# A change to a kernel

A Trainium2 kernel in Tile for eight cores. Each change is traced through the code before it is run; then its result is given, and at the end why.

## The inputs

From the reference program:

~~~python
kernel_name = 'mk_adaln_d1_jaxref_r4_4d9074'
~~~

The reference program's inputs, by name, type and shape, before any split over the cores:

~~~text
L0_attn_x: bfloat16 [4, 1024, 256]
L0_attn_Wq: bfloat16 [256, 256]
L0_attn_Wv: bfloat16 [256, 256]
L0_attn_Wo: bfloat16 [256, 256]
L0_attn_Wg: bfloat16 [256, 256]
L0_attn_beta: bfloat16 [16]
L0_attn_ln_gamma: bfloat16 [256]
L0_attn_ln_beta: bfloat16 [256]
L0_ffn_Wg: bfloat16 [256, 8]
L0_ffn_bg: bfloat16 [8]
L0_ffn_W1: bfloat16 [8, 256, 1024]
L0_ffn_b1: bfloat16 [8, 1024]
L0_ffn_W2: bfloat16 [8, 1024, 256]
L0_ffn_b2: bfloat16 [8, 256]
L0_c: bfloat16 [4, 256]
L0_wmod: bfloat16 [256, 1536]
~~~

## The kernel

This version passes the check below. Parts that the changes do not touch are left out, as marked.

~~~python
import numpy as np
import concourse.bass as bass
from concourse import mybir
from concourse.kernels.custom_comms.operand import get_peer_info
from concourse.libnrt import PhysicalAddress, logical_to_physical_core_id
BF = mybir.dt.bfloat16
F32 = mybir.dt.float32
I32 = mybir.dt.int32
U32 = mybir.dt.uint32
I16 = mybir.dt.int16
ALU = mybir.AluOpType
ACT = mybir.ActivationFunctionType
AX = mybir.AxisListType
D = 256
NT = 4
E = 8
FF = 1024
N0 = 160
NR = N0 - 128
BS = 64
NOV = 3
NBX = 12
W = E * N0
BIG = 512.0
CAP = 1229.0
GROUPS = [list(range(8))]
PIECES = ((0,), (1,), (2,), (3,))
def _rank_pa(arm, r):
    phys = logical_to_physical_core_id(arm.logical - arm.logical % 8 + r, arm.node_id_4)
    return PhysicalAddress.from_phys(phys, node_id=arm.node_id_4)
def input_shard_spec():
    return {
        "L0_attn_x": (("core_a", "core_b"), None, None),
        "L0_c": (("core_a", "core_b"), None),
    }
# ... lines 36 to 59 left out
def kernel(tc, ins, outs):
    nc = tc.nc
    V, S, G, T = nc.vector, nc.scalar, nc.gpsimd, nc.tensor
# ... lines 63 to 69 left out
    with ExitStack() as st:
        cp = st.enter_context(tc.tile_pool(name="const", bufs=1))
        wp = st.enter_context(tc.tile_pool(name="work", bufs=4))
        sta = ExitStack()
        ap = sta.enter_context(tc.tile_pool(name="att", bufs=1))
        ps = sta.enter_context(tc.tile_pool(name="ps", bufs=5, space=bass.MemoryType.PSUM))
        pwarm = sta.enter_context(tc.tile_pool(name="pwarm", bufs=1, space=bass.MemoryType.PSUM))
        psm = sta.enter_context(tc.tile_pool(name="psm", bufs=1, space=bass.MemoryType.PSUM))
        cnt_i = [0]
        cur = [cp]
        def sb(shape, dt=F32, name=None, pool=None):
            pool = pool or cur[0]
            cnt_i[0] += 1
            return pool.tile(shape, dt, name=(name or "t") + str(cnt_i[0]))
        def pst(shape, dt=F32):
            cnt_i[0] += 1
            return ps.tile(shape, dt, tag="g", name="g" + str(cnt_i[0]))
        warm = sb([128, 1], F32, "warm")
        V.memset(warm[:], 0.0)
        S.activation(out=warm[:], in_=warm[:], func=ACT.Gelu_apprx_tanh)
# ... lines 90 to 93 left out
        wz_ps = pwarm.tile([128, 512], F32, name="wz_ps")
        def fill(n):
            for _ in range(n):
                T.matmul(wz_ps[:], lhsT=wz[:, 0:128], rhs=wz[:], start=True, stop=True)
# ... lines 98 to 103 left out
        x_own = sb([128, NT, D], BF, "xo")
        nc.sync.dma_start(out=x_own[:], in_=x_in[0, bass.ds(half * 512, 512), :].rearrange("(i p) d -> p i d", p=128))
        base = sb([128, 768], BF, "base")
        nc.sync.dma_start(out=base[:], in_=base_d[:, :])
# ... lines 108 to 123 left out
        G.memset(onesf[:], 1.0)
        mhalf = sb([128, NT], F32, "mh")
        G.memset(mhalf[:], -0.5)
        hs = sb([16, 16, 16], F32, "hs")
        hsi = sb([16, 16, 16], I32, "hsi")
        G.iota(hsi[:], [[1, 16], [0, 16]], base=0, channel_multiplier=-1)
        G.tensor_scalar(out=hs[:], in0=hsi[:], scalar1=0.0, scalar2=None, op0=ALU.is_equal)
        sel16 = hs[:].rearrange("h a b -> h (a b)")
        gbcol = sb([128, 2, 2], BF, "gb")
        nc.sync.dma_start(out=gbcol[:, 0, :], in_=ins["L0_attn_ln_gamma"].rearrange("(k p) -> p k", p=128))
        nc.sync.dma_start(out=gbcol[:, 1, :], in_=ins["L0_attn_ln_beta"].rearrange("(k p) -> p k", p=128))
        core = sb([128, 192], F32, "core")
        nc.sync.dma_start(out=core[:], in_=core_d[bass.ds(pid, 1), :, :].rearrange("o p f -> (o p) f"))
        small = core[:, 160:192]
        wr = sb([128, 2, E], BF, "wr")
# ... lines 139 to 145 left out
        nc.sync.dma_start(out=b2[:], in_=ins["L0_ffn_b2"][:, :])
        w1 = sb([128, E, 2, FF], BF, "w1")
        w2 = sb([128, E, 8, D], BF, "w2")
        def wload(e):
            nc.sync.dma_start(out=w1[:, e], in_=ins["L0_ffn_W1"][e].rearrange("(k p) f -> p k f", p=128))
            nc.sync.dma_start(out=w2[:, e], in_=ins["L0_ffn_W2"][e].rearrange("(k p) f -> p k f", p=128))
        for e in range(4):
            wload(e)
        iota = sb([128, N0 + BS], I16, "iota")
        G.iota(iota[:], [[1, N0 + BS]], base=int(BIG), channel_multiplier=0)
        onecol = sb([128, 1], BF, "onec")
        G.memset(onecol[:], 1.0 / 256)
        def rstd_of(var_ap, n, floor=False):
            ve = sb([128, n], F32, "ve")
            if floor:
                V.tensor_scalar(out=ve[:], in0=var_ap, scalar1=0.0, scalar2=1e-5, op0=ALU.max, op1=ALU.add)
            else:
                V.tensor_scalar(out=ve[:], in0=var_ap, scalar1=1e-5, scalar2=None, op0=ALU.add)
            r = sb([128, n], F32, "rs")
            G.tensor_tensor(out=r[:], in0=ve[:], in1=mhalf[:, 0:n], op=ALU.pow)
            return r
        def rstd_ms(e2, m, n):
            msq = sb([128, n], F32, "msq")
            V.tensor_tensor(out=msq[:], in0=m, in1=m, op=ALU.mult)
            var = sb([128, n], F32, "var")
            V.tensor_tensor(out=var[:], in0=e2, in1=msq[:], op=ALU.subtract)
            return rstd_of(var[:], n, True)
        def tanh(out, in_, scale):
            S.activation(out=out, in_=in_, func=ACT.Tanh, scale=scale)
        cur[0] = ap
        ET = mybir.EngineType
        man = st.enter_context(ExitStack())
        man.enter_context(tc.manual_schedule(engines={ET.DVE, ET.Activation, ET.Pool, ET.PE}))
        def affine(out, in_, a_, b_, eng=V):
            eng.tensor_scalar(out=out, in0=in_, scalar1=a_, scalar2=b_, op0=ALU.mult, op1=ALU.add)
        lam16 = sb([16, 1], F32, "l16")
        tanh(lam16[:], bet16[:], 0.5)
        tcol = sb([128, 2], F32, "tc")
        tanh(tcol[:], ccol[:], 0.5)
        affine(lam16[:], lam16[:], 0.5, 0.5)
        s2 = sb([128, 2], F32, "s2")
        V.scalar_tensor_tensor(out=s2[:], in0=tcol[:], scalar=1.0, in1=ccol[:], op0=ALU.add, op1=ALU.mult)
        pwr = sb([16, 512], BF, "pwr")
        V.memset(pwr[:, 511:512], 1.0)
        V.tensor_tensor_scan(out=pwr[:, 0:511][:, ::-1], data0=lam16[:].to_broadcast([16, 511]), data1=onesf[0:16, 1:512], initial=1.0, op0=ALU.mult, op1=ALU.mult)
        xps = sb([128, 2, NT], F32, "xps")
        junk = sb([128, D], F32, "junk")
        def psums(i):
            S.activation(out=junk[:], in_=x_prev[:, i, :], func=ACT.Copy, scale=1.0 / 256, accum_out=xps[:, 0, i : i + 1])
            S.activation(out=junk[:], in_=x_prev[:, i, :], func=ACT.Square, scale=1.0 / 16, accum_out=xps[:, 1, i : i + 1])
        fill(9)
        psums(0)
        stt = sb([128, NT, 6], F32, "st")
        mv = sb([128, NT, 2], F32, "mv")
        r1 = {}
        for h_ in range(2):
            for i in (2 * h_, 2 * h_ + 1):
                V.bn_stats(out=stt[:, i, :], in_=x_own[:, i, :])
            for i in (2 * h_, 2 * h_ + 1):
                V.bn_aggr(out=mv[:, i, :], in_=stt[:, i, :])
            r1[h_] = rstd_of(mv[:, 2 * h_ : 2 * h_ + 2, 1], 2)
        psums(1)
        sc = sb([128, 2], BF, "sc")
        S.activation(out=sc[:], in_=s2[:], func=ACT.Copy, scale=0.5)
        wt_ps = psm.tile([128, NT, 16], BF, name="wt_ps", tag="sm2")
# ... lines 211 to 213 left out
        wt = sb([128, 3, NT, 16], BF, "wt")
        S.copy(out=wt[:, 0], in_=wt_ps[:])
        psums(3)
        mcol = sb([128, 12], F32, "mcol", cp)
        mc_ps = psm.tile([128, 32], F32, name="mc_ps", tag="sm")
        for j in range(2):
            T.matmul(mc_ps[:, 12 + j : 13 + j], lhsT=sel16[:, j * 128 : (j + 1) * 128], rhs=lam16[:], start=True, stop=True)
        fill(2)
        def modmm(mc_ps, blks):
            for blk in blks:
                for k in range(2):
                    T.matmul(mc_ps[:, blk : blk + 1], lhsT=wmod[:, k, blk * 128 : (blk + 1) * 128], rhs=sc[:, k : k + 1], start=(k == 0), stop=(k == 1))
        modmm(mc_ps, range(0, 6))
        for i in range(NT):
            T.matmul(mc_ps[:, 16:32], lhsT=ones, rhs=wt[:, 0, i, :], start=(i == 0), stop=(i == NT - 1))
        V.tensor_copy(out=mcol[:, 0:6], in_=mc_ps[:, 0:6])
        V.tensor_scalar(out=mcol[:, 2:4], in0=mcol[:, 2:4], scalar1=1.0, scalar2=None, op0=ALU.add)
        sa, ca1 = mcol[:, 0:2], mcol[:, 2:4]
        sbt, cb1 = mcol[:, 6:8], mcol[:, 8:10]
        wT = {}
        wtp = {}
        def wtrans(nm):
            wT[nm] = sb([128, 2, D], BF, nm + "T")
            wtp[nm] = pst([128, 2, D], BF)
            for k in range(2):
                for m in range(2):
                    T.transpose(wtp[nm][:, k, m * 128 : (m + 1) * 128], wnat[nm][:, m, k * 128 : (k + 1) * 128], ident)
        def wevac(nm, eng=S):
            if eng is S:
                S.copy(out=wT[nm][:], in_=wtp[nm][:])
            else:
                V.tensor_copy(out=wT[nm][:], in_=wtp[nm][:])
# ... lines 246 to 252 left out
        S.copy(out=lamc[:], in_=mc_ps[:, 12:14])
# ... lines 254 to 257 left out
        xn = sb([128, NT, D], BF, "xn")
        def norm(xs_, i, out, r, nm, eng):
            if eng is V:
                V.tensor_scalar(out=out[:, i, :], in0=xs_[:, i, :], scalar1=r, scalar2=nm, op0=ALU.mult, op1=ALU.add)
            else:
                S.activation(out=out[:, i, :], in_=xs_[:, i, :], func=ACT.Identity, scale=r, bias=nm)
        def nmr1(h_):
            t = slice(2 * h_, 2 * h_ + 2)
            V.scalar_tensor_tensor(out=nmr[:, t], in0=mv[:, t, 0], scalar=-1.0, in1=r1[h_][:], op0=ALU.mult, op1=ALU.mult)
        def norm1(i, eng):
            norm(x_own, i, xn, r1[i // 2][:, i % 2 : i % 2 + 1], nmr[:, i : i + 1], eng)
        msq = sb([128, NT], F32, "msq")
        V.tensor_tensor(out=msq[:], in0=xps[:, 0, :], in1=xps[:, 0, :], op=ALU.mult)
        nmr1(0)
        varp = sb([128, NT], F32, "varp")
        V.tensor_tensor(out=varp[:], in0=xps[:, 1, :], in1=msq[:], op=ALU.subtract)
# ... lines 274 to 284 left out
        S.activation(out=hT[:, 0, :], in_=tps[0][:], func=ACT.Identity, scale=ca1[:, 0:1], bias=sa[:, 0:1])
        fill(2)
        V.tensor_tensor(out=wt[:, 1], in0=wt_ps[:], in1=rp[:].unsqueeze(2).to_broadcast([128, NT, 16]), op=ALU.mult)
        V.tensor_tensor(out=wt[:, 2], in0=wt[:, 1], in1=xps[:, 0, :].unsqueeze(2).to_broadcast([128, NT, 16]), op=ALU.mult)
        V.tensor_scalar(out=hT[:, 1, :], in0=tps[1][:], scalar1=ca1[:, 1:2], scalar2=sa[:, 1:2], op0=ALU.mult, op1=ALU.add)
        hp_ps = psm.tile([128, 32], F32, name="hp_ps", tag="sm2")
        for k in range(2):
            for i in range(NT):
                T.matmul(hp_ps[:, k * 16 : (k + 1) * 16], lhsT=x_prev[:, i, k * 128 : (k + 1) * 128], rhs=wt[:, 1, i, :], start=(k + i == 0), stop=False, skip_group_check=True)
        for k in range(2):
            for i in range(NT):
                T.matmul(hp_ps[:, k * 16 : (k + 1) * 16], lhsT=mones[:], rhs=wt[:, 2, i, :], start=False, stop=(i == NT - 1), skip_group_check=True)
        hp = sb([128, 2, 16], BF, "hp")
        for k in range(2):
            V.scalar_tensor_tensor(out=hp[:, k, :], in0=hp_ps[:, k * 16 : (k + 1) * 16], scalar=ca1[:, k : k + 1], in1=saw[:, k, :], op0=ALU.mult, op1=ALU.add)
        def proj(nm, j):
            o = pst([128, 512])
            for k in range(2):
                T.matmul(o[:], lhsT=wT[nm][:, k, j * 128 : (j + 1) * 128], rhs=hT[:, k, :], start=(k == 0), stop=(k == 1))
            return o
        wevac("Wg")
        wevac("Wq")
        v_ps = [proj("Wv", 0)]
        cv_ps = psm.tile([128, 2, 16], F32, name="cv_ps", tag="sm")
# ... lines 309 to 316 left out
        gac = sb([128, 3, 2], F32, "gac")
        G.tensor_scalar(out=gac[:, 0, :], in0=mcol[:, 4:6], scalar1=0.0, scalar2=2.0, op0=ALU.is_ge, op1=ALU.mult)
        G.tensor_scalar(out=gac[:, 0, :], in0=gac[:, 0, :], scalar1=-1.0, scalar2=None, op0=ALU.add)
        G.tensor_tensor(out=gac[:, 1, :], in0=gac[:, 0, :], in1=mcol[:, 4:6], op=ALU.mult)
        G.tensor_scalar(out=gac[:, 1, :], in0=gac[:, 1, :], scalar1=0.25, scalar2=0.5, op0=ALU.max, op1=ALU.mult)
        G.tensor_tensor(out=gac[:, 2, :], in0=gac[:, 0, :], in1=gac[:, 1, :], op=ALU.mult)
        wos = sb([128, 2, D], BF, "wos")
        gbf = sb([128, 2, 2], F32, "gbf")
        G.tensor_copy(out=gbf[:], in_=gbcol[:])
        scb = sb([128, 2, 128], BF, "scb")
        G.tensor_copy(out=scb[:], in_=sc[:].unsqueeze(2).to_broadcast([128, 2, 128]))
        for m in range(2):
            G.tensor_scalar(out=wos[:, m, :], in0=wnat["Wo"][:, m, :], scalar1=gac[:, 2, m : m + 1], scalar2=None, op0=ALU.mult)
        state = sb([128, 2, 512], BF, "state")
        y = sb([128, 2, 512], BF, "y")
# ... lines 332 to 335 left out
        def scan(j):
            V.tensor_tensor_scan(out=state[:, j, :], data0=lamc[:, j : j + 1].to_broadcast([128, 512]), data1=v_ps[j][:], initial=carry[:, j : j + 1], op0=ALU.mult, op1=ALU.add)
        scan(0)
        scan(1)
        mc2_ps = psm.tile([128, 12], F32, name="mc2_ps", tag="sm")
        g_ps = [proj("Wg", 0)]
        q_ps = [proj("Wq", 0)]
        tanh(th[:, 0, :], g_ps[0][:], 0.5)
        S.copy(out=gsb[:], in_=g_ps[0][:])
        G.tensor_tensor(out=th[:, 0, :], in0=th[:, 0, :], in1=gsb[:], op=ALU.mult)
        G.tensor_tensor(out=gate[:, 0, :], in0=th[:, 0, :], in1=gsb[:], op=ALU.add)
        S.copy(out=qs[:, 0, :], in_=q_ps[0][:])
        q_ps.append(proj("Wq", 1))
        modmm(mc2_ps, range(6, 10))
        g_ps.append(proj("Wg", 1))
        S.copy(out=qs[:, 1, :], in_=q_ps[1][:])
        tanh(th[:, 1, :], g_ps[1][:], 0.5)
        for j in range(2):
            V.tensor_tensor(out=y[:, j, :], in0=state[:, j, :], in1=qs[:, j, :], op=ALU.mult)
        V.scalar_tensor_tensor(out=gate[:, 1, :], in0=th[:, 1, :], scalar=1.0, in1=g_ps[1][:], op0=ALU.add, op1=ALU.mult)
        z = sb([128, 2, 512], BF, "z")
        yc2 = sb([128, 2, 512], BF, "yc2")
        wogb = sb([128, 2, 2, D], BF, "wogb")
        tp = pst([128, 2, D], BF)
        for k in range(2):
            for m in range(2):
                T.transpose(tp[:, k, m * 128 : (m + 1) * 128], wos[:, m, k * 128 : (k + 1) * 128], ident)
        for k in range(2):
            V.tensor_scalar(out=wogb[:, 1, k, :], in0=tp[:, k, :], scalar1=gbf[:, 1, k : k + 1], scalar2=None, op0=ALU.mult)
        yc_ps = [pst([128, 512]), pst([128, 512])]
        for k in range(2):
            for j in range(2):
                T.matmul(yc_ps[j][:], lhsT=(cd if k == j else co), rhs=y[:, k, :], start=(k == 0), stop=(k == 1))
        for j in range(2):
            S.activation(out=yc2[:, j, :], in_=yc_ps[j][:], func=ACT.Square)
        for j in range(2):
            V.tensor_tensor(out=z[:, j, :], in0=gate[:, j, :], in1=yc_ps[j][:], op=ALU.mult)
        for k in range(2):
            S.activation(out=wogb[:, 0, k, :], in_=tp[:, k, :], func=ACT.Copy, scale=gbf[:, 0, k : k + 1])
        csb = sb([128, NT, D], F32, "csb")
        cps, aps = [], []
        def cmm(t_):
            h_, i = divmod(t_, 2)
            if i == 0:
                cps.append(pst([128, 2, D]))
            T.matmul(cps[h_][:, i, :], lhsT=ident, rhs=x_own[:, t_, :], start=(i == 0), stop=False, skip_group_check=True)
            for k in range(2):
                T.matmul(cps[h_][:, i, :], lhsT=gate[:, k, t_ * 128 : (t_ + 1) * 128], rhs=wogb[:, 1, k, :], start=False, stop=(k == 1), skip_group_check=True)
        cmm(0)
        var_ps = psm.tile([128, NT], F32, name="var_ps", tag="sm2")
        for i in range(NT):
            for k in range(2):
                T.matmul(var_ps[:, i : i + 1], lhsT=yc2[:, k, i * 128 : (i + 1) * 128], rhs=onecol[:], start=(k == 0), stop=(k == 1))
        r2 = rstd_of(var_ps[:], NT)
        for t_ in range(1, NT):
            cmm(t_)
        V.tensor_copy(out=csb[:, 0:2, :], in_=cps[0][:])
        S.copy(out=csb[:, 2:4, :], in_=cps[1][:])
        V.tensor_copy(out=mcol[:, 6:10], in_=mc2_ps[:, 6:10])
        V.tensor_scalar(out=mcol[:, 8:10], in0=mcol[:, 8:10], scalar1=1.0, scalar2=None, op0=ALU.add)
        x1 = sb([128, NT, D], F32, "x1", cp)
        xs = sb([128, 2, NT], F32, "xs")
        for h_ in range(2):
            aps.append(pst([128, 2, D]))
            for i in range(2):
                t_ = 2 * h_ + i
                for k in range(2):
                    T.matmul(aps[h_][:, i, :], lhsT=z[:, k, t_ * 128 : (t_ + 1) * 128], rhs=wogb[:, 0, k, :], start=(k == 0), stop=(k == 1))
        mr_ps = pst([128, D])
        for k in range(2):
            T.matmul(mr_ps[:], lhsT=scb[:, k, :], rhs=wmod[:, k, 1280:1536], start=(k == 0), stop=(k == 1))
        fill(8)
        def x1_of(i):
            V.scalar_tensor_tensor(out=x1[:, i, :], in0=aps[i // 2][:, i % 2, :], scalar=r2[:, i : i + 1], in1=csb[:, i, :], op0=ALU.mult, op1=ALU.add, accum_out=xs[:, 0, i : i + 1])
            S.activation(out=junk[:], in_=x1[:, i, :], func=ACT.Square, scale=1.0 / 16, accum_out=xs[:, 1, i : i + 1])
        cur[0] = cp
        b1c = sb([128, E, 8], F32, "b1c")
        b1p = psm.tile([128, 64], BF, name="b1p", tag="sm2")
        T.transpose(b1p[:], b1n[:], ident[0:64, 0:64])
        xn2 = sb([128, NT, D], BF, "xn2")
        h2T = sb([128, 2, 512], BF, "h2T")
        mm2, r3, nm2 = {}, {}, {}
        def ln2_stats(h_):
            t = slice(2 * h_, 2 * h_ + 2)
            mm2[h_] = sb([128, 2], F32, "mm2")
            V.tensor_scalar(out=mm2[h_][:], in0=xs[:, 0, t], scalar1=-1.0 / 256, scalar2=None, op0=ALU.mult)
            r3[h_] = rstd_ms(xs[:, 1, t], mm2[h_][:], 2)
        def ln2_norm(h_, engs):
            nm2[h_] = sb([128, 2], F32, "nm2")
            V.tensor_tensor(out=nm2[h_][:], in0=mm2[h_][:], in1=r3[h_][:], op=ALU.mult)
            for i, eng in enumerate(engs):
                norm(x1, 2 * h_ + i, xn2, r3[h_][:, i : i + 1], nm2[h_][:, i : i + 1], eng)
            tps = [pst([128, 256], BF), pst([128, 256], BF)]
            for i in range(2):
                for k in range(2):
                    T.transpose(tps[k][:, i * 128 : (i + 1) * 128], xn2[:, 2 * h_ + i, k * 128 : (k + 1) * 128], ident)
            return tps
        def ln2_evac(h_, k, tps):
            c = slice(256 * h_, 256 * h_ + 256)
            if k == 0:
                S.activation(out=h2T[:, 0, c], in_=tps[0][:], func=ACT.Identity, scale=cb1[:, 0:1], bias=sbt[:, 0:1])
            else:
                V.tensor_scalar(out=h2T[:, 1, c], in0=tps[1][:], scalar1=cb1[:, 1:2], scalar2=sbt[:, 1:2], op0=ALU.mult, op1=ALU.add)
        lg_ps = {}
        mx = sb([128, NT, 8], F32, "mx")
        mi = sb([128, NT, 8], U32, "mi")
        def lmm(h_):
            lg_ps[h_] = psm.tile([128, 2, E], F32, name="lg_ps", tag=("sm", "sm2")[h_])
            for n in range(2):
                i = 2 * h_ + n
                T.matmul(lg_ps[h_][:, n, :], lhsT=ones, rhs=bg[:], start=(n == 0), stop=False, skip_group_check=True)
                for k in range(2):
                    T.matmul(lg_ps[h_][:, n, :], lhsT=h2T[:, k, i * 128 : (i + 1) * 128], rhs=wr[:, k, :], start=False, stop=(k == 1), skip_group_check=True)
        def top(h_):
            for n in range(2):
                V.max(out=mx[:, 2 * h_ + n, :], in_=lg_ps[h_][:, n, :])
            for n in range(2):
                V.max_index(out=mi[:, 2 * h_ + n, :], in_max=mx[:, 2 * h_ + n, :], in_values=lg_ps[h_][:, n, :])
        for i in range(NT):
            x1_of(i)
        ln2_stats(0)
        ln2_stats(1)
        S.copy(out=b1c[:].rearrange("p e f -> p (e f)"), in_=b1p[:])
        gbx = sb([128, 3, D], F32, "gbx")
        S.copy(out=gbx[:, 0, :], in_=mr_ps[:])
        ta = ln2_norm(0, (V, S))
        ln2_evac(0, 0, ta)
        fill(1)
        tb = ln2_norm(1, (V, V))
        ln2_evac(0, 1, ta)
        lmm(0)
        for k in range(2):
            ln2_evac(1, k, tb)
        fill(1)
        top(0)
        lmm(1)
        fill(3)
        top(1)
        G.tensor_scalar(out=gbx[:, 1, :], in0=gbx[:, 0, :], scalar1=0.0, scalar2=2.0, op0=ALU.is_ge, op1=ALU.mult)
        G.tensor_scalar(out=gbx[:, 1, :], in0=gbx[:, 1, :], scalar1=-1.0, scalar2=None, op0=ALU.add)
        G.tensor_tensor(out=gbx[:, 2, :], in0=gbx[:, 1, :], in1=gbx[:, 0, :], op=ALU.mult)
        G.tensor_scalar(out=gbx[:, 2, :], in0=gbx[:, 2, :], scalar1=0.25, scalar2=None, op0=ALU.max)
        G.tensor_tensor(out=gbx[:, 0, :], in0=gbx[:, 2, :], in1=gbx[:, 1, :], op=ALU.mult)
        gbrow = gbx[:, 0, :]
        oh = sb([128, NT, 2, E], BF, "oh")
        io8 = small[:, 0:8].unsqueeze(1).unsqueeze(1).to_broadcast([128, NT, 2, E])
        V.tensor_tensor(out=oh[:], in0=mi[:, :, 0:2].unsqueeze(3).to_broadcast([128, NT, 2, E]), in1=io8, op=ALU.is_equal)
        sel = sb([128, NT, E], BF, "sel")
        V.tensor_tensor(out=sel[:], in0=oh[:, :, 0, :], in1=oh[:, :, 1, :], op=ALU.add)
        re_ps = psm.tile([128, NT + 1, E], F32, name="re_ps", tag="sm2")
        for i in range(NT):
            for j in range(i + 1):
                T.matmul(re_ps[:, i, :], lhsT=(ranku if j == i else ones), rhs=sel[:, j, :], start=(j == 0), stop=(j == i))
        for j in range(NT):
            T.matmul(re_ps[:, NT, :], lhsT=ones, rhs=sel[:, j, :], start=(j == 0), stop=(j == NT - 1))
        rank = sb([128, NT + 1, E], F32, "rank")
        V.tensor_copy(out=rank[:], in_=re_ps[:])
        n8 = rank[:, NT, :]
        tot_ps = psm.tile([128, 16], F32, name="tot_ps", tag="sm")
# ... lines 495 to 497 left out
        tot = sb([128, 16], F32, "tot")
        S.copy(out=tot[:], in_=tot_ps[:])
        S.copy(out=w1[0:1, 4:8, 0, 0:1], in_=tot[0:1, 0:4].rearrange("p (e o) -> p e o", o=1))
        man.close()
        for e in range(4, E):
            wload(e)
        sta.close()
        pacc = st.enter_context(tc.tile_pool(name="pacc", bufs=1, space=bass.MemoryType.PSUM))
        pg = st.enter_context(tc.tile_pool(name="pg", bufs=1, space=bass.MemoryType.PSUM))
        ph = st.enter_context(tc.tile_pool(name="ph", bufs=2, space=bass.MemoryType.PSUM))
        py = st.enter_context(tc.tile_pool(name="py", bufs=2, space=bass.MemoryType.PSUM))
        pq = st.enter_context(tc.tile_pool(name="pq", bufs=1, space=bass.MemoryType.PSUM))
        xgp = st.enter_context(tc.tile_pool(name="xgp", bufs=6))
        htp = st.enter_context(tc.tile_pool(name="htp", bufs=6))
        allc = sb([8, 16], F32, "allc")
        with tc.collective(replica_groups=GROUPS, shared_outs=[allc[:]], sems=1) as cc:
            (recv,) = cc.sems
            inc_ = cc.remote_dma_broadcast_einops(allc[:], tot[0:1, :], remote_sem=recv, repeat="R p f -> S (R p) f")
            cc.wait_inc(recv, inc_, acquire=[allc[:]])
        Ps = {}
        Pr = sb([128, NT, E * NR], BF, "Pr")
        Po = sb([128, NT, (NOV + 1) * BS], BF, "Po")
        hts = {}
        hto = sb([128, 8, (NOV + 1) * BS], BF, "hto")
        def build(e):
            Ps[e] = xgp.tile([128, NT, N0], BF, name="P")
            for i in range(NT):
                eng = G if i == 3 and e > 1 else V
                eng.tensor_scalar(out=Ps[e][:, i, :], in0=iota[:, 0:N0], scalar1=rank[:, i, e : e + 1], scalar2=None, op0=ALU.is_equal)
            G.tensor_copy(out=Pr[:, :, e * NR : (e + 1) * NR], in_=Ps[e][:, :, 128:N0])
        def gather(key, pv, n):
            gp = pg.tile([128, 2, N0], F32, name="gp")
            gk = [gp[:, 0, 0:n], gp[:, 1, 0:n]]
            if key == 0:
                gk[1] = ph.tile([128, N0], F32, name="h_ps")[:, 0:n]
            xg = xgp.tile([128, 2, N0], BF, name="xg")
            for i in range(NT):
                for k in range(2):
                    T.matmul(gk[k], lhsT=xn2[:, i, k * 128 : (k + 1) * 128], rhs=pv(i), start=(i == 0 and (k == 0 or key == 0)), stop=(i == NT - 1), skip_group_check=True)
                    yield
            for k in range(2):
                if key == 0 and k == 1:
                    S.activation(out=xg[:, k, 0:n], in_=gk[k], func=ACT.Identity, scale=cb1[:, k : k + 1], bias=sbt[:, k : k + 1])
                else:
                    V.tensor_scalar(out=xg[:, k, 0:n], in0=gk[k], scalar1=cb1[:, k : k + 1], scalar2=sbt[:, k : k + 1], op0=ALU.mult, op1=ALU.add)
            xgs[key] = xg
        def up(xg, n, w, bias, out):
            for f in range(8):
                h_ps = ph.tile([128, N0], F32, name="h_ps")
                for k in range(2):
                    T.matmul(h_ps[:, 0:n], lhsT=w(k, f), rhs=xg[:, k, 0:n], start=(k == 0), stop=(k == 1))
                S.activation(out=out(f), in_=h_ps[:, 0:n], func=ACT.Gelu_apprx_tanh, bias=bias(f))
                yield
        def run(*gens):
            gens = list(gens)
            while gens:
                for g in list(gens):
                    if next(g, 0) == 0:
                        gens.remove(g)
        xgs = {}
        man2 = st.enter_context(ExitStack())
        man2.enter_context(tc.manual_schedule(engines={ET.Activation, ET.PE}))
        build(0)
        run(gather(0, lambda i: Ps[0][:, i, :], N0))
        build(1)
        nreg = [None]
        ex, inc = sb([128, E], F32, "ex"), sb([128, E], F32, "inc")
        eji = sb([128, NBX + 1], I32, "eji")
        oe = sb([128, NBX, E], F32, "oe")
        w1o = sb([128, NOV, 2, FF], BF, "w1o")
        w2o = sb([128, NOV, 8, D], BF, "w2o")
        rx = sb([128, NT, E], F32, "rx")
        oc = sb([128, NT, NOV + 1], F32, "oc")
        b1o = sb([128, NOV + 1, 8], F32, "b1o")
        def oregs():
            cmpn = sb([128, E, 8], F32, "cmpn")
            V.tensor_tensor(out=cmpn[:], in0=n8.unsqueeze(2).to_broadcast([128, E, 8]), in1=small[:, 8:16].unsqueeze(1).to_broadcast([128, E, 8]), op=ALU.is_gt)
            nb = sb([128, E], F32, "nb")
            V.tensor_reduce(out=nb[:], in_=cmpn[:], op=ALU.add, axis=AX.X)
            V.tensor_tensor_scan(out=inc[:], data0=onesf[:, 0:8], data1=nb[:], initial=0.0, op0=ALU.mult, op1=ALU.add)
            V.tensor_tensor(out=ex[:], in0=inc[:], in1=nb[:], op=ALU.subtract)
            jio = small[:, 16 : 16 + NBX].unsqueeze(2).to_broadcast([128, NBX, E])
            le = sb([128, NBX, E], F32, "le")
            V.tensor_tensor(out=le[:], in0=inc[:].unsqueeze(1).to_broadcast([128, NBX, E]), in1=jio, op=ALU.is_le)
            ej = sb([128, NBX], F32, "ej")
            V.tensor_reduce(out=ej[:], in_=le[:], op=ALU.add, axis=AX.X)
            V.tensor_scalar(out=eji[:, 0:NBX], in0=ej[:], scalar1=7.0, scalar2=None, op0=ALU.min)
            V.tensor_copy(out=eji[:, NBX : NBX + 1], in_=inc[:, 7:8])
            V.tensor_tensor(out=oe[:], in0=ex[:].unsqueeze(1).to_broadcast([128, NBX, E]), in1=jio, op=ALU.is_le)
            V.tensor_tensor(out=oe[:], in0=oe[:], in1=le[:], op=ALU.subtract)
            for j in range(NOV):
# ... lines 589 to 595 left out
        def bsl(j):
            j = min(j, NOV)
            return slice(j * BS, (j + 1) * BS)
        def oprep(j, onehot, rows_):
            t1 = wp.tile([128, NT, E], F32, name="t1")
            V.tensor_tensor(out=t1[:], in0=rows_, in1=onehot.unsqueeze(1).to_broadcast([128, NT, E]), op=ALU.mult)
            V.tensor_reduce(out=oc[:, :, j], in_=t1[:], op=ALU.add, axis=AX.X)
            if j < NOV:
                V.tensor_scalar(out=oc[:, :, j], in0=oc[:, :, j], scalar1=-64.0 * j, scalar2=None, op0=ALU.add)
            t2 = wp.tile([128, 8, E], F32, name="t2")
            V.tensor_tensor(out=t2[:], in0=b1c[:].rearrange("p e f -> p f e"), in1=onehot.unsqueeze(1).to_broadcast([128, 8, E]), op=ALU.mult)
            V.tensor_reduce(out=b1o[:, j, :], in_=t2[:], op=ALU.add, axis=AX.X)
            for i in range(NT):
                V.tensor_scalar(out=Po[:, i, bsl(j)], in0=iota[:, N0 : N0 + BS], scalar1=oc[:, i, j : j + 1], scalar2=None, op0=ALU.is_equal)
        acc_ps = pacc.tile([128, NT, D], F32, name="acc_ps", tag="acc")
        Gt = sb([128, NT, E], BF, "Gt")
        b2g = sb([8, D], BF, "b2g")
        G.tensor_tensor(out=b2g[:], in0=b2[:], in1=gbrow[0:8, :], op=ALU.mult)
        def capacity():
# ... lines 615 to 621 left out
            cu_ps = pq.tile([128, NT + 2, 16], F32, name="cu_ps", tag="ct")
            def ohr(i):
                return oh[:, i, :, :].rearrange("p k e -> p (k e)")
# ... lines 625 to 645 left out
            gT_ps = pq.tile([8, 512], BF, name="gT_ps", tag="ct")
# ... lines 647 to 653 left out
        def ctile(pv, n, out):
            ct_ps = pq.tile([128, 512], BF, name="ct_ps", tag="ct")
            for i in range(NT):
                T.transpose(ct_ps[0:n, i * 128 : (i + 1) * 128], pv(i), ident)
            ct = wp.tile([128, 512], BF, name="ct")
            V.tensor_copy(out=ct[0:n, :], in_=ct_ps[0:n, :])
            out.append(ct)
            yield
        def combine(ct, n, y):
            for i in range(NT):
                T.matmul(acc_ps[:, i, :], lhsT=ct[0:n, i * 128 : (i + 1) * 128], rhs=y[0:n, :], start=False, stop=False, skip_group_check=True)
                yield
        def main_down(e):
            o = []
            yield from ctile(lambda i: Ps[e][:, i, 0:128], 128, o)
            yp = py.tile([128, 264], F32, name="yp")
            for f in range(8):
                T.matmul(yp[:, 0:256], lhsT=hts[e][:, f, 0:128], rhs=w2[:, e, f, :], start=(f == 0), stop=(f == 7), skip_group_check=True)
                yield
            for i in range(NT):
                T.matmul(yp[:, 256:257], lhsT=Ps[e][:, i, 0:128], rhs=Gt[:, i, e : e + 1], start=False, stop=(i == NT - 1), skip_group_check=True)
            gs = wp.tile([128, 1], F32, name="gs")
            V.tensor_copy(out=gs[:], in_=yp[:, 256:257])
            y = wp.tile([128, D], BF, name="ye")
            V.scalar_tensor_tensor(out=y[:], in0=yp[:, 0:256], scalar=gs[:], in1=gbrow, op0=ALU.mult, op1=ALU.mult)
            yield "w"
            yield from combine(o[0], 128, y)
        def cols_down(pv, parts, n, gate):
            o = []
            yield from ctile(pv, n, o)
            yt_ps = py.tile([128, 264], F32, name="yp")
# ... lines 685 to 693 left out
            yt = wp.tile([128, 2, 128], BF, name="yt")
            V.tensor_copy(out=yt[:, :, 0:c], in_=yt_ps[:, 0:256].rearrange("p (m c) -> p m c", m=2)[:, :, 0:c])
            yield "w"
            yr_ps = pq.tile([128, D], BF, name="yr_ps", tag="ct")
            for m in range(2):
                T.transpose(yr_ps[0:c, m * 128 : (m + 1) * 128], yt[:, m, 0:c], ident)
            y = wp.tile([128, D], BF, name="ye")
# ... lines 701 to 703 left out
        def obl_down(grp, w2f):
            n = BS * len(grp)
            c0 = min(grp[0], NOV) * BS
            parts = [(lambda f, j=j: hto[:, f, bsl(j)], BS, lambda f, m, j=j: w2f(j, f, m)) for j in grp]
            def gate(ps_):
                gv = ps_[0:n, 256:264]
                for i in range(NT):
                    T.matmul(gv, lhsT=Po[:, i, c0 : c0 + n], rhs=Gt[:, i, :], start=False, stop=(i == NT - 1), skip_group_check=True)
                gs = wp.tile([128, 1], F32, name="gs")
                gm = wp.tile([128, E], F32, name="gm")
                for q, j in enumerate(grp):
                    r = slice(q * BS, (q + 1) * BS)
                    V.scalar_tensor_tensor(out=gm[r, :], in0=ps_[r, 256:264], scalar=1.0, in1=oe[r, j, :], op0=ALU.mult, op1=ALU.mult, accum_out=gs[r, :])
                return gs
            return cols_down(lambda i: Po[:, i, c0 : c0 + n], parts, n, gate)
        def rem_down(g):
            es = range(4 * g, 4 * g + 4)
            parts = [(lambda f, x=x: hts[x][:, f, 128:N0], NR, lambda f, m, x=x: w2[:, x, f, m * 128 : (m + 1) * 128]) for x in es]
            def gate(ps_):
                for i in range(NT):
                    T.matmul(ps_[:, 256:260], lhsT=Pr[:, i, g * 128 : (g + 1) * 128], rhs=Gt[:, i, 4 * g : 4 * g + 4], start=False, stop=(i == NT - 1), skip_group_check=True)
                gs = wp.tile([128, 1], F32, name="gs")
                gm = wp.tile([128, E], F32, name="gm")
                V.scalar_tensor_tensor(out=gm[:, 0:4], in0=ps_[:, 256:260], scalar=1.0, in1=small[:, 28:32], op0=ALU.mult, op1=ALU.mult, accum_out=gs[:])
                return gs
            return cols_down(lambda i: Pr[:, i, g * 128 : (g + 1) * 128], parts, 128, gate)
        def w1s(j, k, f):
            return w1o[:, j, k, f * 128 : (f + 1) * 128]
        def w2s(j, f, m):
            return w2o[:, j, f, m * 128 : (m + 1) * 128]
        def main_up(e):
            hts[e] = htp.tile([128, 8, N0], BF, name="ht")
            return up(xgs.pop(e), N0, lambda k, f: w1[:, e, k, f * 128 : (f + 1) * 128], lambda f: b1c[:, e, f : f + 1], lambda f: hts[e][:, f, :])
        def o_up(j, w1f):
            return up(xgs.pop(8 + j), BS, lambda k, f: w1f(j, k, f), lambda f: b1o[:, j, f : f + 1], lambda f: hto[:, f, bsl(j)])
        def o_gather(j):
            return gather(8 + j, lambda i: Po[:, i, bsl(j)], BS)
        units = [0, 1, 2, 3, 8, 4, 9, 5, 10, 6, 7]
        side = []
        def pull(n):
            while n > 0 and side:
                v = next(side[0], 0)
                if v == 0:
                    side.pop(0)
                    continue
                if v == "w" and len(side) > 1:
                    side.insert(1, side.pop(0))
                n -= 1
        held = 13
        cap = capacity()
        plan = ((1, 4), (1, 5), (2, 2), (2, 4))
        for u_i, u in enumerate(units):
            if u == 7:
                last_rem = rem_down(1)
            if u < 6:
                build(u + 2)
            if u == 2:
                for j in range(NOV):
                    oprep(j, oe[:, j, :], rx[:])
            nxt = units[u_i + 1] if u_i + 1 < len(units) else None
            g = iter(())
            if nxt is not None:
                g = o_gather(nxt - 8) if nxt >= 8 else gather(nxt, lambda i: Ps[nxt][:, i, :], N0)
            uu = main_up(u) if u < 8 else o_up(u - 8, w1s)
            if u < 2:
                side.append(main_down(u))
            for f in range(8):
                next(uu)
                next(g, 0)
                next(g, 0)
                if (u, f) in plan:
                    next(cap, 0)
                if u > 1:
                    pull(1 if u in (2, 3, 6, 7) else 2)
                elif u + f > 0:
                    next(side[u if f > 1 else 0])
                if u == 7:
                    for _ in range(min(2, held)):
                        next(last_rem)
                        held -= 1
            run(g)
            if u == 1:
                oregs()
                side.reverse()
            if 1 < u < 7:
                side.append(main_down(u))
            if u == 3:
                side.append(rem_down(0))
            if u == 9:
                side.append(obl_down([0, 1], w2s))
            if u == 10:
                side.append(obl_down([2], w2s))
        while held:
            next(last_rem)
            held -= 1
        d1 = main_down(7)
        side.extend([last_rem, d1])
        while len(side) > 2:
            pull(1)
        pull(5 + 10 + 1)
        run(d1, last_rem)
        man2.close()
        with tc.If(nreg[0] > NOV):
            exj, incj, rxj = sb([128, E], F32, "exj"), sb([128, E], F32, "incj"), sb([128, NT, E], F32, "rxj")
            V.tensor_scalar(out=exj[:], in0=ex[:], scalar1=float(NOV), scalar2=None, op0=ALU.subtract)
            V.tensor_scalar(out=incj[:], in0=inc[:], scalar1=float(NOV), scalar2=None, op0=ALU.subtract)
            V.tensor_scalar(out=rxj[:], in0=rx[:], scalar1=64.0 * NOV, scalar2=None, op0=ALU.subtract)
            with tc.For_i(0, nreg[0] - NOV):
                lej = wp.tile([128, E], F32, name="lej")
                V.tensor_scalar(out=lej[:], in0=incj[:], scalar1=0.0, scalar2=None, op0=ALU.is_le)
                ejf = wp.tile([128, 1], F32, name="ejf")
                V.tensor_reduce(out=ejf[:], in_=lej[:], op=ALU.add, axis=AX.X)
                ejx = wp.tile([128, 1], I32, name="ejx")
                V.tensor_scalar(out=ejx[:], in0=ejf[:], scalar1=7.0, scalar2=None, op0=ALU.min)
                V.scalar_tensor_tensor(out=oe[:, NOV, :], in0=exj[:], scalar=0.0, in1=lej[:], op0=ALU.is_le, op1=ALU.subtract)
                oprep(NOV, oe[:, NOV, :], rxj[:])
                for t_, d_ in ((exj, 1.0), (incj, 1.0), (rxj, 64.0)):
                    V.tensor_scalar(out=t_[:], in0=t_[:], scalar1=d_, scalar2=None, op0=ALU.subtract)
                er = T.value_load(ejx[0:1, 0:1], min_val=0, max_val=7)
                run(o_gather(NOV))
                run(o_up(NOV, lambda j, k, f: w1[:, bass.ds(er, 1), k, f * 128 : (f + 1) * 128].rearrange("p o f -> p (o f)")))
                run(obl_down([NOV], lambda j, f, m: w2[:, bass.ds(er, 1), f, m * 128 : (m + 1) * 128].rearrange("p o f -> p (o f)")))
        mine = sb([128, NT * D], BF, "mine")
        for i in range(NT):
            V.tensor_tensor(out=mine[:, i * D : (i + 1) * D], in0=acc_ps[:, i, :], in1=x1[:, i, :], op=ALU.add)
        every = sb([128, len(PIECES), 8, NT * D // len(PIECES)], BF, "every")
        out_v = outs[0].rearrange("b (h i p) d -> p i (b h) d", h=2, i=NT, p=128)
        with tc.collective(replica_groups=GROUPS, shared_outs=[every[:]], sems=len(PIECES)) as cc:
            for arm in tc.SwitchCoreId([mybir.EngineType.Pool, mybir.EngineType.SP, mybir.EngineType.Activation]):
                r = arm.logical % 8
                if r:
                    pa = _rank_pa(arm, 0)
                    mask = get_peer_info(arm.pa, pa).peer_dma_mask
                    for q, ii in enumerate(PIECES):
                        i0, i1 = ii[0], ii[-1] + 1
# ... lines 839 to 845 left out
                        )
                else:
                    cc.wait_entry_barrier(synchronizes=[every[:]])
                    got = sum(get_peer_info(_rank_pa(arm, x), arm.pa).peer_dma_mask.bit_count() for x in range(1, 8))
                    for i in range(NT):
                        (nc.sync if i % 2 == 0 else nc.scalar).dma_start(out=out_v[:, i, 0, :], in_=mine[:, i * D : (i + 1) * D])
                    for q, ii in enumerate(PIECES):
                        cc.wait_inc(cc.sems[q], got, acquire=[every[:, q]])
                        for n, i in enumerate(ii):
                            eng = nc.sync if q % 2 == 0 else nc.scalar
                            eng.dma_start(out=out_v[:, i, 1:8, :], in_=every[:, q, 1:8, n * D : (n + 1) * D])
~~~

## The check

Each version is built for the chip and then run in the instruction-level simulator with its race detector on. The run must end, and the outputs must be finite and agree with the reference within bounds. A version can fail by a data race, a semaphore race, a deadlock, NaN or inf, wrong values, a read of memory that it has not written, or a refusal by the build. The simulator fills memory that was never written with NaN and refuses most reads of bytes that still belong to an earlier tile. Tile gives a tile its slot at its first write; tiles of one tag take their slots in the order in which the code first writes them, while other ready work may be reordered; a deadlock over slots is found when the kernel is built.

## Change 1, to the kernel above

~~~diff
--- before.py
+++ after.py
@@ -164,12 +164,6 @@
             r = sb([128, n], F32, "rs")
             G.tensor_tensor(out=r[:], in0=ve[:], in1=mhalf[:, 0:n], op=ALU.pow)
             return r
-        def rstd_ms(e2, m, n):
-            msq = sb([128, n], F32, "msq")
-            V.tensor_tensor(out=msq[:], in0=m, in1=m, op=ALU.mult)
-            var = sb([128, n], F32, "var")
-            V.tensor_tensor(out=var[:], in0=e2, in1=msq[:], op=ALU.subtract)
-            return rstd_of(var[:], n, True)
         def tanh(out, in_, scale):
             S.activation(out=out, in_=in_, func=ACT.Tanh, scale=scale)
         cur[0] = ap
@@ -352,7 +346,9 @@
         tanh(th[:, 1, :], g_ps[1][:], 0.5)
         for j in range(2):
             V.tensor_tensor(out=y[:, j, :], in0=state[:, j, :], in1=qs[:, j, :], op=ALU.mult)
+        V.tensor_copy(out=mcol[:, 6:10], in_=mc2_ps[:, 6:10])
         V.scalar_tensor_tensor(out=gate[:, 1, :], in0=th[:, 1, :], scalar=1.0, in1=g_ps[1][:], op0=ALU.add, op1=ALU.mult)
+        V.tensor_scalar(out=mcol[:, 8:10], in0=mcol[:, 8:10], scalar1=1.0, scalar2=None, op0=ALU.add)
         z = sb([128, 2, 512], BF, "z")
         yc2 = sb([128, 2, 512], BF, "yc2")
         wogb = sb([128, 2, 2, D], BF, "wogb")
@@ -368,8 +364,9 @@
                 T.matmul(yc_ps[j][:], lhsT=(cd if k == j else co), rhs=y[:, k, :], start=(k == 0), stop=(k == 1))
         for j in range(2):
             S.activation(out=yc2[:, j, :], in_=yc_ps[j][:], func=ACT.Square)
-        for j in range(2):
+        def zmul(j):
             V.tensor_tensor(out=z[:, j, :], in0=gate[:, j, :], in1=yc_ps[j][:], op=ALU.mult)
+        zmul(0)
         for k in range(2):
             S.activation(out=wogb[:, 0, k, :], in_=tp[:, k, :], func=ACT.Copy, scale=gbf[:, 0, k : k + 1])
         csb = sb([128, NT, D], F32, "csb")
@@ -386,21 +383,28 @@
         for i in range(NT):
             for k in range(2):
                 T.matmul(var_ps[:, i : i + 1], lhsT=yc2[:, k, i * 128 : (i + 1) * 128], rhs=onecol[:], start=(k == 0), stop=(k == 1))
-        r2 = rstd_of(var_ps[:], NT)
-        for t_ in range(1, NT):
-            cmm(t_)
-        V.tensor_copy(out=csb[:, 0:2, :], in_=cps[0][:])
-        S.copy(out=csb[:, 2:4, :], in_=cps[1][:])
-        V.tensor_copy(out=mcol[:, 6:10], in_=mc2_ps[:, 6:10])
-        V.tensor_scalar(out=mcol[:, 8:10], in0=mcol[:, 8:10], scalar1=1.0, scalar2=None, op0=ALU.add)
+        ve2 = sb([128, NT], F32, "ve2")
+        V.tensor_scalar(out=ve2[:], in0=var_ps[:], scalar1=1e-5, scalar2=None, op0=ALU.add)
+        r2 = sb([128, NT], F32, "r2")
+        for h_ in range(2):
+            t = slice(2 * h_, 2 * h_ + 2)
+            G.tensor_tensor(out=r2[:, t], in0=ve2[:, t], in1=mhalf[:, t], op=ALU.pow)
+        zmul(1)
+        cmm(1)
+        S.copy(out=csb[:, 0:2, :], in_=cps[0][:])
+        cmm(2)
         x1 = sb([128, NT, D], F32, "x1", cp)
         xs = sb([128, 2, NT], F32, "xs")
-        for h_ in range(2):
+        def amm(h_):
             aps.append(pst([128, 2, D]))
             for i in range(2):
                 t_ = 2 * h_ + i
                 for k in range(2):
-                    T.matmul(aps[h_][:, i, :], lhsT=z[:, k, t_ * 128 : (t_ + 1) * 128], rhs=wogb[:, 0, k, :], start=(k == 0), stop=(k == 1))
+                    T.matmul(aps[h_][:, i, :], lhsT=z[:, k, t_ * 128 : (t_ + 1) * 128], rhs=wogb[:, 0, k, :], start=(k + i == 0), stop=(k == 1), skip_group_check=True)
+        amm(0)
+        cmm(3)
+        S.copy(out=csb[:, 2:4, :], in_=cps[1][:])
+        amm(1)
         mr_ps = pst([128, D])
         for k in range(2):
             T.matmul(mr_ps[:], lhsT=scb[:, k, :], rhs=wmod[:, k, 1280:1536], start=(k == 0), stop=(k == 1))
@@ -415,11 +419,16 @@
         xn2 = sb([128, NT, D], BF, "xn2")
         h2T = sb([128, 2, 512], BF, "h2T")
         mm2, r3, nm2 = {}, {}, {}
-        def ln2_stats(h_):
+        msq2, var2 = {}, {}
+        def ln2_mean(h_):
             t = slice(2 * h_, 2 * h_ + 2)
+            msq2[h_] = sb([128, 2], F32, "msq")
+            V.scalar_tensor_tensor(out=msq2[h_][:], in0=xs[:, 0, t], scalar=1.0 / 65536, in1=xs[:, 0, t], op0=ALU.mult, op1=ALU.mult)
             mm2[h_] = sb([128, 2], F32, "mm2")
             V.tensor_scalar(out=mm2[h_][:], in0=xs[:, 0, t], scalar1=-1.0 / 256, scalar2=None, op0=ALU.mult)
-            r3[h_] = rstd_ms(xs[:, 1, t], mm2[h_][:], 2)
+        def ln2_var(h_):
+            var2[h_] = sb([128, 2], F32, "var")
+            V.tensor_tensor(out=var2[h_][:], in0=xs[:, 1, 2 * h_ : 2 * h_ + 2], in1=msq2[h_][:], op=ALU.subtract)
         def ln2_norm(h_, engs):
             nm2[h_] = sb([128, 2], F32, "nm2")
             V.tensor_tensor(out=nm2[h_][:], in0=mm2[h_][:], in1=r3[h_][:], op=ALU.mult)
@@ -451,18 +460,23 @@
                 V.max(out=mx[:, 2 * h_ + n, :], in_=lg_ps[h_][:, n, :])
             for n in range(2):
                 V.max_index(out=mi[:, 2 * h_ + n, :], in_max=mx[:, 2 * h_ + n, :], in_values=lg_ps[h_][:, n, :])
-        for i in range(NT):
+        for i in range(3):
             x1_of(i)
-        ln2_stats(0)
-        ln2_stats(1)
+        ln2_mean(0)
+        x1_of(3)
+        ln2_var(0)
+        ln2_mean(1)
+        r3[0] = rstd_of(var2[0][:], 2, True)
+        ln2_var(1)
+        r3[1] = rstd_of(var2[1][:], 2, True)
         S.copy(out=b1c[:].rearrange("p e f -> p (e f)"), in_=b1p[:])
         gbx = sb([128, 3, D], F32, "gbx")
         S.copy(out=gbx[:, 0, :], in_=mr_ps[:])
         ta = ln2_norm(0, (V, S))
-        ln2_evac(0, 0, ta)
         fill(1)
-        tb = ln2_norm(1, (V, V))
-        ln2_evac(0, 1, ta)
+        tb = ln2_norm(1, (V, S))
+        for k in range(2):
+            ln2_evac(0, k, ta)
         lmm(0)
         for k in range(2):
             ln2_evac(1, k, tb)
@@ -522,7 +536,7 @@
         def build(e):
             Ps[e] = xgp.tile([128, NT, N0], BF, name="P")
             for i in range(NT):
-                eng = G if i == 3 and e > 1 else V
+                eng = G if e > 3 or (i == 3 and e > 1) else V
                 eng.tensor_scalar(out=Ps[e][:, i, :], in0=iota[:, 0:N0], scalar1=rank[:, i, e : e + 1], scalar2=None, op0=ALU.is_equal)
             G.tensor_copy(out=Pr[:, :, e * NR : (e + 1) * NR], in_=Ps[e][:, :, 128:N0])
         def gather(key, pv, n):
@@ -754,6 +768,29 @@
         plan = ((1, 4), (1, 5), (2, 2), (2, 4))
         for u_i, u in enumerate(units):
             if u == 7:
+                man2.close()
+                with tc.If(nreg[0] > NOV):
+                    exj, incj, rxj = sb([128, E], F32, "exj"), sb([128, E], F32, "incj"), sb([128, NT, E], F32, "rxj")
+                    V.tensor_scalar(out=exj[:], in0=ex[:], scalar1=float(NOV), scalar2=None, op0=ALU.subtract)
+                    V.tensor_scalar(out=incj[:], in0=inc[:], scalar1=float(NOV), scalar2=None, op0=ALU.subtract)
+                    V.tensor_scalar(out=rxj[:], in0=rx[:], scalar1=64.0 * NOV, scalar2=None, op0=ALU.subtract)
+                    with tc.For_i(0, nreg[0] - NOV):
+                        lej = wp.tile([128, E], F32, name="lej")
+                        V.tensor_scalar(out=lej[:], in0=incj[:], scalar1=0.0, scalar2=None, op0=ALU.is_le)
+                        ejf = wp.tile([128, 1], F32, name="ejf")
+                        V.tensor_reduce(out=ejf[:], in_=lej[:], op=ALU.add, axis=AX.X)
+                        ejx = wp.tile([128, 1], I32, name="ejx")
+                        V.tensor_scalar(out=ejx[:], in0=ejf[:], scalar1=7.0, scalar2=None, op0=ALU.min)
+                        V.scalar_tensor_tensor(out=oe[:, NOV, :], in0=exj[:], scalar=0.0, in1=lej[:], op0=ALU.is_le, op1=ALU.subtract)
+                        oprep(NOV, oe[:, NOV, :], rxj[:])
+                        for t_, d_ in ((exj, 1.0), (incj, 1.0), (rxj, 64.0)):
+                            V.tensor_scalar(out=t_[:], in0=t_[:], scalar1=d_, scalar2=None, op0=ALU.subtract)
+                        er = T.value_load(ejx[0:1, 0:1], min_val=0, max_val=7)
+                        run(o_gather(NOV))
+                        run(o_up(NOV, lambda j, k, f: w1[:, bass.ds(er, 1), k, f * 128 : (f + 1) * 128].rearrange("p o f -> p (o f)")))
+                        run(obl_down([NOV], lambda j, f, m: w2[:, bass.ds(er, 1), f, m * 128 : (m + 1) * 128].rearrange("p o f -> p (o f)")))
+                man3 = st.enter_context(ExitStack())
+                man3.enter_context(tc.manual_schedule(engines={ET.Activation, ET.PE}))
                 last_rem = rem_down(1)
             if u < 6:
                 build(u + 2)
@@ -802,27 +839,7 @@
             pull(1)
         pull(5 + 10 + 1)
         run(d1, last_rem)
-        man2.close()
-        with tc.If(nreg[0] > NOV):
-            exj, incj, rxj = sb([128, E], F32, "exj"), sb([128, E], F32, "incj"), sb([128, NT, E], F32, "rxj")
-            V.tensor_scalar(out=exj[:], in0=ex[:], scalar1=float(NOV), scalar2=None, op0=ALU.subtract)
-            V.tensor_scalar(out=incj[:], in0=inc[:], scalar1=float(NOV), scalar2=None, op0=ALU.subtract)
-            V.tensor_scalar(out=rxj[:], in0=rx[:], scalar1=64.0 * NOV, scalar2=None, op0=ALU.subtract)
-            with tc.For_i(0, nreg[0] - NOV):
-                lej = wp.tile([128, E], F32, name="lej")
-                V.tensor_scalar(out=lej[:], in0=incj[:], scalar1=0.0, scalar2=None, op0=ALU.is_le)
-                ejf = wp.tile([128, 1], F32, name="ejf")
-                V.tensor_reduce(out=ejf[:], in_=lej[:], op=ALU.add, axis=AX.X)
-                ejx = wp.tile([128, 1], I32, name="ejx")
-                V.tensor_scalar(out=ejx[:], in0=ejf[:], scalar1=7.0, scalar2=None, op0=ALU.min)
-                V.scalar_tensor_tensor(out=oe[:, NOV, :], in0=exj[:], scalar=0.0, in1=lej[:], op0=ALU.is_le, op1=ALU.subtract)
-                oprep(NOV, oe[:, NOV, :], rxj[:])
-                for t_, d_ in ((exj, 1.0), (incj, 1.0), (rxj, 64.0)):
-                    V.tensor_scalar(out=t_[:], in0=t_[:], scalar1=d_, scalar2=None, op0=ALU.subtract)
-                er = T.value_load(ejx[0:1, 0:1], min_val=0, max_val=7)
-                run(o_gather(NOV))
-                run(o_up(NOV, lambda j, k, f: w1[:, bass.ds(er, 1), k, f * 128 : (f + 1) * 128].rearrange("p o f -> p (o f)")))
-                run(obl_down([NOV], lambda j, f, m: w2[:, bass.ds(er, 1), f, m * 128 : (m + 1) * 128].rearrange("p o f -> p (o f)")))
+        man3.close()
         mine = sb([128, NT * D], BF, "mine")
         for i in range(NT):
             V.tensor_tensor(out=mine[:, i * D : (i + 1) * D], in0=acc_ps[:, i, :], in1=x1[:, i, :], op=ALU.add)
~~~

### Trace

1. The diff in order.
 - `rstd_ms` is deleted.
 - `mcol[:, 6:10]` is copied from `mc2_ps` earlier, between the `y` products and `gate[:, 1]`.
 - The z product becomes `zmul(j)`, with `zmul(1)` after the variance add.
 - `rstd_of(var_ps)` becomes `ve2`, plus two half-width pows into `r2`.
 - `cmm`, the `csb` copies and the new `amm` are interleaved. Both `csb` copies go to ScalarE. `amm` starts with `k + i == 0`.
 - LN2 statistics split into `ln2_mean` and `ln2_var`, with `msq2` and `var2`.
 - `ln2_norm(1, (V, S))` now precedes both evacuations of `ta`.
 - `build(e)` uses GpSimd throughout for e > 3.
 - The overflow `If` moves to the start of unit 7, between `man2.close()` and a new `man3`.

2. Does any reader of `rstd_ms` remain? Its one printed caller was `ln2_stats`, which also goes. The x_prev variance is written out as `msq` and `varp` before the left-out lines 274 to 284, so that path has its own arithmetic. No printed line uses the deleted name.

3. Early `mcol` copy. `modmm(mc2_ps, range(6, 10))` precedes it in the code, so columns 6 to 9 are written. In each column k=0 starts and k=1 accumulates at once, so a later start that clears the bank's bits finds nothing unfinished. The following `g_ps` projection on TensorE does not wait for this copy, so there is no cycle. `sbt` and `cb1` are views of `mcol` and are first read later, in `ln2_evac`. The earlier `gac` reads take `mcol[:, 4:6]`, other bytes. The next "sm" tile is `lg_ps[0]`, written long after the copy.

4. Variance path. `ve2` reads one PSUM operand on VectorE and writes SBUF. GpSimd then reads `ve2` and `mhalf[:, t]`, both SBUF, shapes [128, 2] for t = 0:2 and 2:4, so all four columns of `r2` are written. The next "sm2" tile `b1p` waits only for the `ve2` read. VectorE order is `zmul(0)`, `ve2`, `zmul(1)`. The matmuls into `var_ps` need `yc2` from ScalarE and `onecol`, not `z`. Hence VectorE waiting there cannot block them.

5. Does the new `start` lose a sum in `aps`? The tile is [128, 2, 256] fp32, 2048 bytes, one bank. i=0,k=0 starts: bits of the bank cleared, columns 0 to 255 overwritten. i=0,k=1 adds. i=1,k=0 has no start and finds columns 256 to 511 clear, so it overwrites; k=1 adds. By the Trainium skill's PSUM page a matmul without `first_mm` overwrites where the bit is clear, so the result is exact. `cmm(3)` between the two `amm` calls writes `cps[1]`, another tile and bank.

6. Slots of tag "g", five buffers. First writes run tp, yc0, yc1, cps0, cps1, aps0, aps1, mr, ta0, ta1, tb0, tb1.
 - aps0 needs a free slot, such as that of tp: its last readers are the ScalarE `wogb[:, 0, k]` writes, ahead of the first `csb` copy.
 - aps1 needs one more, such as that of yc0, freed by `zmul(0)` and Square.
 - mr needs one more, such as that of yc1, freed by `zmul(1)`, which `amm(0)` already required through `z`.
 - ta0 and ta1 need two more, such as those of cps0 and cps1, freed by the two `csb` copies on ScalarE.
 - tb0 and tb1 need two more, such as those of aps0 (`x1_of(0)`, `x1_of(1)`) and aps1 (`x1_of(2)`, `x1_of(3)`).

 Delaying the evacuation of ta means ta0, ta1, tb0, tb1 may live together: four of the five. It fits.

7. Could the in-order engines still form a circle there? ScalarE: `csb` 0:2 needs `cmm(1)`, TensorE's next work; `csb` 2:4 needs `cmm(3)`, after `amm(0)`, which needs `z` and `wogb[:, 0]`, both issued earlier. Later ScalarE runs norm of token tile 1, norm of tile 3, then `ln2_evac(0, 0)`. Norm 3 needs `r3[1]` and `nm2[1]`, from VectorE and GpSimd, neither waiting for an evacuation. The tb transposes need norms 2 and 3 only. Then `lmm(0)` reads `h2T` after both k evacuations. The chain runs forward.

8. LN2 values. `msq2 = (xs/65536)*xs` is the square of sum/256, and `mm2` keeps -sum/256. `ln2_mean(0)` reads columns 0 and 1 after `x1_of(0..2)`. `ln2_var(0)` reads `xs[:, 1, 0:2]`, written by ScalarE squares of tiles 0 and 1, and Tile adds that wait. For h_=1, `x1_of(3)` precedes `ln2_mean(1)`. The floor argument `True` is kept in both `rstd_of` calls, and `r3` is assigned before `ln2_norm` reads it.

9. `build` for e = 4..7. Operands are `iota` (int16 SBUF), `rank[:, i, e:e+1]` (SBUF) and `Ps` (SBUF); nothing is in PSUM. The Pr copy on GpSimd reads what other Q7 cores do not own? Both act partition by partition, and Tile orders them anyway. Tag "P" has six slots: `build(6)` at u=4 needs one freed slot, such as that of `Ps[0]` or `Ps[1]`, whose `main_down` readers are queued from units 0 and 1. `build(7)` at u=5 can take the other likewise.

10. Moved `If`: are its inputs ready? `nreg`, `inc`, `ex`, `rx` and `oe` come from `oregs` at u=1 (partly left out), before unit 7. `b1o`, `Po`, `oc` and `hto` use index NOV = 3 in the loop, which the three static blocks 0..2 do not touch. `oe[:, 3, :]` is overwritten, while `obl_down` for blocks 0..2 reads rows 0, 1 and 2. `w1` and `w2` with dynamic `er` wait for all eight loads. `acc_ps` accumulates with `start=False`; `capacity` (partly left out) has had its four planned steps by (2, 4), so sums simply commute.

11. Do suspended generators in `side` starve the loop of slots? At entry to u=7, `side` may hold a half-run `main_down` or `obl_down`. A suspended one can own one "yp" until its "w" yield, where the printed `main_down` has already read it out. The "w" swap starts the next one only after that. So at most one "yp" is held and the loop needs one: two buffers suffice. `last_rem` is created after the `If` and holds nothing yet. "ct" PSUM in `ctile` is copied out before the yield, leaving its single buffer free. "gp" was drained by `run(g)` for unit 7. In `xgp`, `xgs[7]` takes one of six "xg" slots; `h_ps` of unit 6 are finished. For the wp tags, the two rotated generators plus the loop need about three of four. The interior of `cols_down` is partly left out, and its yr lines are not guessed at.

12. Name and context checks. `xgs.pop(11)` follows `o_gather(NOV)`. `run` has its own `g`, and `u`, `nxt` are untouched by the block. `t_` is overwritten but no later line depends on its value. `man2.close()` is called once and `man3.close()` ends the new context before `mine`. The small tiles exj, incj and rxj existed before, so space hardly moves. Tiles such as a part-filled "yp" keep their accumulation bits across the `If`, since the loop's matmuls use another bank.

13. Weighing: no printed line shows an unwritten read, a lost sum or a cycle. The riskiest change is the `If` in mid-pipeline with live tiles; the line `if v == "w" and len(side) > 1:` together with the reads before `yield "w"` keeps at most one "yp" held. The remaining risk is slot or register bookkeeping in left-out lines. The forecast is a pass.

Verdict before the run: it passes the check (chance of passing: 80 in 100).

### Result

The version passed the check.

## Why change 1 passed

A near version deadlocked:

~~~text
concourse.bass_interp.DeadlockException: Deadlock detected!
Tile yp_1860 (needed by I-1751, BassTileConditionalBlock from kernel.py::811) is waiting for a slot of tag 'yp' (without tag= or offset=, a tile's tag is its name) of pool 'py' (bufs=2); all of that tag's slots are held by yp_1647, yp_1701.
If the tiles on a line above must be live at the same time, raise bufs= for their tag or give some of them another tag.
Core 0, ins I-1903, InstTensorScalarPtr from kernel.py::730 deadlocked waiting for instruction I-1883, InstTensorScalarPtr from kernel.py::730 to start in instruction I-1903
[cut]
~~~

From that version to this one:

~~~diff
--- before.py
+++ after.py
@@ -769,4 +769,27 @@
         for u_i, u in enumerate(units):
             if u == 7:
+                man2.close()
+                with tc.If(nreg[0] > NOV):
+                    exj, incj, rxj = sb([128, E], F32, "exj"), sb([128, E], F32, "incj"), sb([128, NT, E], F32, "rxj")
+                    V.tensor_scalar(out=exj[:], in0=ex[:], scalar1=float(NOV), scalar2=None, op0=ALU.subtract)
+                    V.tensor_scalar(out=incj[:], in0=inc[:], scalar1=float(NOV), scalar2=None, op0=ALU.subtract)
+                    V.tensor_scalar(out=rxj[:], in0=rx[:], scalar1=64.0 * NOV, scalar2=None, op0=ALU.subtract)
+                    with tc.For_i(0, nreg[0] - NOV):
+                        lej = wp.tile([128, E], F32, name="lej")
+                        V.tensor_scalar(out=lej[:], in0=incj[:], scalar1=0.0, scalar2=None, op0=ALU.is_le)
+                        ejf = wp.tile([128, 1], F32, name="ejf")
+                        V.tensor_reduce(out=ejf[:], in_=lej[:], op=ALU.add, axis=AX.X)
+                        ejx = wp.tile([128, 1], I32, name="ejx")
+                        V.tensor_scalar(out=ejx[:], in0=ejf[:], scalar1=7.0, scalar2=None, op0=ALU.min)
+                        V.scalar_tensor_tensor(out=oe[:, NOV, :], in0=exj[:], scalar=0.0, in1=lej[:], op0=ALU.is_le, op1=ALU.subtract)
+                        oprep(NOV, oe[:, NOV, :], rxj[:])
+                        for t_, d_ in ((exj, 1.0), (incj, 1.0), (rxj, 64.0)):
+                            V.tensor_scalar(out=t_[:], in0=t_[:], scalar1=d_, scalar2=None, op0=ALU.subtract)
+                        er = T.value_load(ejx[0:1, 0:1], min_val=0, max_val=7)
+                        run(o_gather(NOV))
+                        run(o_up(NOV, lambda j, k, f: w1[:, bass.ds(er, 1), k, f * 128 : (f + 1) * 128].rearrange("p o f -> p (o f)")))
+                        run(obl_down([NOV], lambda j, f, m: w2[:, bass.ds(er, 1), f, m * 128 : (m + 1) * 128].rearrange("p o f -> p (o f)")))
+                man3 = st.enter_context(ExitStack())
+                man3.enter_context(tc.manual_schedule(engines={ET.Activation, ET.PE}))
                 last_rem = rem_down(1)
             if u < 6:
@@ -808,27 +831,4 @@
             if u == 10:
                 side.append(obl_down([2], w2s))
-        man2.close()
-        with tc.If(nreg[0] > NOV):
-            exj, incj, rxj = sb([128, E], F32, "exj"), sb([128, E], F32, "incj"), sb([128, NT, E], F32, "rxj")
-            V.tensor_scalar(out=exj[:], in0=ex[:], scalar1=float(NOV), scalar2=None, op0=ALU.subtract)
-            V.tensor_scalar(out=incj[:], in0=inc[:], scalar1=float(NOV), scalar2=None, op0=ALU.subtract)
-            V.tensor_scalar(out=rxj[:], in0=rx[:], scalar1=64.0 * NOV, scalar2=None, op0=ALU.subtract)
-            with tc.For_i(0, nreg[0] - NOV):
-                lej = wp.tile([128, E], F32, name="lej")
-                V.tensor_scalar(out=lej[:], in0=incj[:], scalar1=0.0, scalar2=None, op0=ALU.is_le)
-                ejf = wp.tile([128, 1], F32, name="ejf")
-                V.tensor_reduce(out=ejf[:], in_=lej[:], op=ALU.add, axis=AX.X)
-                ejx = wp.tile([128, 1], I32, name="ejx")
-                V.tensor_scalar(out=ejx[:], in0=ejf[:], scalar1=7.0, scalar2=None, op0=ALU.min)
-                V.scalar_tensor_tensor(out=oe[:, NOV, :], in0=exj[:], scalar=0.0, in1=lej[:], op0=ALU.is_le, op1=ALU.subtract)
-                oprep(NOV, oe[:, NOV, :], rxj[:])
-                for t_, d_ in ((exj, 1.0), (incj, 1.0), (rxj, 64.0)):
-                    V.tensor_scalar(out=t_[:], in0=t_[:], scalar1=d_, scalar2=None, op0=ALU.subtract)
-                er = T.value_load(ejx[0:1, 0:1], min_val=0, max_val=7)
-                run(o_gather(NOV))
-                run(o_up(NOV, lambda j, k, f: w1[:, bass.ds(er, 1), k, f * 128 : (f + 1) * 128].rearrange("p o f -> p (o f)")))
-                run(obl_down([NOV], lambda j, f, m: w2[:, bass.ds(er, 1), f, m * 128 : (m + 1) * 128].rearrange("p o f -> p (o f)")))
-        man3 = st.enter_context(ExitStack())
-        man3.enter_context(tc.manual_schedule(engines={ET.Activation, ET.PE}))
         while held:
             next(last_rem)
~~~

The risky place is the pool `py`, which has `bufs=2` for tag `yp`, when the overflow block is traced between half-run generators. The block runs `obl_down([NOV], ...)` through `cols_down`, which takes a `yp` of its own. Tile schedules everything inside an `If` as one unit, so a tile whose remaining uses are ordered behind the block cannot be released before it.

Unit 7 is the last of `units`. In this version the `If` stands at its start, before `last_rem = rem_down(1)`. Of the printed generators that take a `yp`, only those in `side` can be suspended, and the `"w"` hand-over lets the next one start after `main_down` has read its `yp` out. By the printed lines at most one slot is held, so the block gets the other.

In the near version the `If` came after the loop over units. By then unit 7 had advanced `last_rem` by 13 steps (`min(2, held)`: six trips of two, one of one). The message names two holders, `yp_1647` and `yp_1701`, and the conditional block waiting for `yp_1860`. Likely one holder is `last_rem`'s and the other belongs to the front of `side`. Their remaining uses come after the block, so neither slot could be freed. The slot rule and the count of two holders are the message's; which generators own them is inferred, since part of `cols_down` is left out. The kernel before the change had drained all generators with `run(d1, last_rem)` before the `If`.

On a chip. No chip run of this version is shown, and a pass in the simulator leaves that open.

The trace in hindsight. The forecast was right. Step 11 decided it: it counted the suspended `yp` tiles at entry to unit 7, found at most one, and noted that `last_rem` is created after the `If`. The near run shows that this is what matters. Step 11's claim about `cols_down` after its `"w"` yield rests on left-out lines, and "about three of four" for the `wp` tags is an estimate; the pass shows that the slots suffice in the build and the simulator, not that the counts are exact. Step 6's slot count for tag `g` recounts correctly, and step 10's loop index 3 does not meet blocks 0 to 2.

To carry over. When a Tile `If` is moved among suspended generators, count the slots of each tag that tiles used on both sides of the block hold, and check that the block's own tiles still find a free one.
